# A change to a kernel

A Trainium2 kernel in raw Bass. Each change is traced through the code before it is run; then its result is given, and at the end why.

## The inputs

From the reference program:

~~~python
kernel_name = 'mk_audio_tower_d1_tok_audfeat256_r4_5b3251'
~~~

The reference program's inputs, by name, type and shape:

~~~text
x: float32 [16, 256, 64]
L0_tok_w: float32 [5, 1, 64]
L0_tok_b: float32 [64]
L0_tok_gamma: float32 [64]
L0_tok_beta: float32 [64]
L0_tok_alpha: float32 [64]
L0_attn_rotations: float32 [1, 64, 4, 4]
L0_attn_norm1_g: float32 [64]
L0_attn_norm1_b: float32 [64]
L0_attn_q_w: float32 [64, 64]
L0_attn_kv_w: float32 [64, 128]
L0_attn_norm2_g: float32 [64]
L0_attn_norm2_b: float32 [64]
L0_attn_fc1_w: float32 [64, 256]
L0_attn_fc1_b: float32 [256]
L0_attn_fc2_w: float32 [256, 64]
L0_attn_fc2_b: float32 [64]
L0_ffn_Wr: float32 [64, 8]
L0_ffn_W1s: float32 [64, 256]
L0_ffn_b1s: float32 [256]
L0_ffn_W2s: float32 [256, 64]
L0_ffn_b2s: float32 [64]
L0_ffn_W1p: float32 [8, 64, 256]
L0_ffn_b1p: float32 [8, 256]
L0_ffn_W2p: float32 [8, 256, 64]
L0_ffn_b2p: float32 [8, 64]
~~~

## The kernel

This version passes the check below.

~~~python
from contextlib import ExitStack
import numpy as np
import concourse.bass as bass
from concourse import mybir
F32 = mybir.dt.float32
F16 = mybir.dt.float16
U32 = mybir.dt.uint32
ALU = mybir.AluOpType
ACT = mybir.ActivationFunctionType
AX = mybir.AxisListType.X
P = 128
C = 64
E = 8
FF = 256
NB, T2 = 16, 256
T = T2 // 2
GN_EPS = 1e-3
LN_EPS = 1e-5
TAPS = 5
HASHES, BUCKETS, HEADS = 4, 8, 8
M = HASHES * BUCKETS
GB = 4
GROUPS = NB // GB
TOK = GB * T
PAIRS = E // 2
CHUNKS = 2 + 2 * E
STEPS = CHUNKS // 2
MASKED = float(2.0 ** 100)
TINY = 1e-30
FULL = 8192.0
STAGE_SLOTS = 18
STAGE_AT = (0, 10, 20, 30)
MOE_RATE = 2
STEP_SLOT = [2 * k + 3 for k in range(STEPS - 1)] + [CHUNKS]
Z_SLOT = [STEP_SLOT[2 + 2 * j] for j in range(PAIRS)]
MBC_SLOT = {4: (0, 1), 5: (2, 3)}
LAST = CHUNKS + 1
MOE_STRIDE = CHUNKS
def schedule():
    order, tick, turn = [], 0, 0
    turns = [[(g, turn - MOE_STRIDE * g) for g in range(GROUPS) if 0 <= turn - MOE_STRIDE * g <= LAST]
             for turn in range(MOE_STRIDE * (GROUPS - 1) + LAST + 1)]
    while turn < len(turns):
        stages = [(g, tick - STAGE_AT[g]) for g in range(GROUPS) if 0 <= tick - STAGE_AT[g] < STAGE_SLOTS]
        order += [("head", g, slot) for g, slot in stages]
        for k in range(MOE_RATE if stages or tick < STAGE_AT[-1] else 1):
            if turn < len(turns) and all(tick >= STAGE_AT[g] + STAGE_SLOTS for g, _ in turns[turn]):
                order += [("moe", g, slot) for g, slot in turns[turn]]
                turn += 1
            if k == 0:
                order += [("stage", g, slot) for g, slot in stages]
        tick += 1
    return order
ORDER = schedule()
def expert(n):
    return (n - 2) // 4 * 2 + (n - 2) % 2
def part(n):
    return (n - 2) // 2 % 2
def columns(sections):
    at, starts = 0, {}
    for name, width in sections:
        starts[name] = at
        at += width
    return starts, at
STEM, N_STEM = columns([("conv_w", TAPS * C), ("conv_b", C), ("gamma", C), ("beta", C), ("alpha", C), ("fc2_b", C)])
EARLY, N_EARLY = columns([
    ("b1p", 2 * E), ("b1s", 2), ("fc1_b", 2), ("b2p", PAIRS), ("b2s", 1), ("g1", 1), ("b1", 1), ("g2", 1), ("b2", 1),
    ("q", C), ("rot", 16), ("fc1", FF), ("wr", E), ("kv", 2 * C),
    ("ident", P), ("fold", C), ("hmask", HEADS), ("vmask", 2 * C), ("pri", BUCKETS), ("iota", E), ("sel", PAIRS * P),
    ("kcol", 1)])
LATE, N_LATE = columns([("w1s", FF), ("w1p", E * FF), ("fc2", 2 * C), ("w2s", 2 * C), ("w2p", E * 2 * C)])
def constants():
    p = np.arange(P)[:, None]
    hmask = np.zeros((P, HEADS), np.float32)
    hmask[:C] = p[:C] // 8 == np.arange(HEADS)
    hmask[C] = 1.0
    chan = np.arange(C)[None, :]
    kcol = np.zeros((P, 1), np.float32)
    kcol[C], kcol[C + 1] = MASKED, -MASKED
    return {
        "ident": np.eye(P),
        "fold": np.tile(np.eye(C), (2, 1)),
        "hmask": hmask,
        "vmask": np.concatenate([p // M + 4 * h == chan // 8 for h in range(2)], 1),
        "pri": np.tile(8.0 - np.arange(BUCKETS), (P, 1)),
        "iota": np.tile(np.arange(E), (P, 1)),
        "sel": np.concatenate([(p % 8 == 2 * j + np.arange(P)[None, :] // C) & (p < 16) for j in range(PAIRS)], 1),
        "kcol": kcol,
    }
def build(nc, xp, stem_d, early_d, late_d, out):
    (WQ, WROT, WFC1, WR, W1S, W1P), NW = (0, 64, 96, 352, 360, 616), 616 + E * FF
    SEGS = [(WQ, C), (WROT, 32), (WFC1, FF), (WR, E), (W1S, FF), (W1P, E * FF)]
    HEAD = 4
    ctx = ExitStack()
    with ctx:
        def sb(name, shape, dt=F32):
            return ctx.enter_context(nc.sbuf_tensor(name, shape, dt))
        def ring(name, shape, dt=F32):
            pair = [sb(f"{name}{k}", shape, dt) for k in range(2)]
            return lambda g: pair[g % 2]
        stem = sb("stem", [P, N_STEM])
        early = sb("early", [P, N_EARLY])
        late = sb("late", [P, N_LATE])
        ident16 = sb("ident16", [P, P], F16)
        sel16 = sb("sel16", [16, PAIRS, P], F16)
        ones_mean = sb("ones_mean", [P, P])
        ones_row = sb("ones_row", [1, P])
        nhalf = sb("nhalf", [P, 8])
        x_taps = sb("x_taps", [P, GROUPS, GB, TAPS * C])
        prod = sb("prod", [P, GB, TAPS * C])
        y_all = sb("y_all", [P, NB, C])
        wall = sb("wall", [P, WR])
        w_hi = sb("w_hi", [P, NW], F16)
        w_lo = sb("w_lo", [P, NW], F16)
        w_amax = sb("w_amax", [P, 6])
        w_max = sb("w_max", [P, 6])
        w_some = sb("w_some", [P, 6])
        w_pow = sb("w_pow", [P, 6])
        w_scale = sb("w_scale", [P, 6])
        w_inv = sb("w_inv", [P, 6])
        inv_q = sb("inv_q", [P, 1])
        inv_r = sb("inv_r", [P, 1])
        gb1 = sb("gb1", [C, C + 1])
        kaug = sb("kaug", [C + 2, C + 1])
        vaug = sb("vaug", [C + 2, C])
        bq = sb("bq", [C, 1])
        brot = sb("brot", [1, GB, HASHES, 2, 4])
        bfc1 = sb("bfc1", [P, 2])
        ysum = ring("ysum", [P, GB])
        yc = ring("yc", [P, GB, C])
        ysq = ring("ysq", [P, GB, C])
        sqs = ring("sqs", [P, GB])
        gve = ring("gve", [P, GB])
        grstd = ring("grstd", [P, GB])
        h1 = ring("h1", [P, GB, C])
        st = ring("st", [P, 3, GB, 6])
        mv = ring("mv", [P, 3, GB, 2])
        vv1 = ring("vv1", [P, 2, GB])
        rr1 = ring("rr1", [P, 2, GB])
        vv2 = ring("vv2", [P, GB])
        rr2 = ring("rr2", [P, GB])
        vv3 = ring("vv3", [P, GB])
        rr3 = ring("rr3", [P, GB])
        xhat = ring("xhat", [P, GB, C + 1])
        xa = ring("xa", [P, GB, C])
        xs1 = ring("xs1", [P, GB, 2, C], F16)
        xT1 = ring("xT1", [P, TOK], F16)
        qT = ring("qT", [C + 1, TOK])
        rmax = ring("rmax", [P, GB * HASHES])
        req = ring("req", [P, GB * HASHES, BUCKETS])
        rfirst = ring("rfirst", [P, GB * HASHES])
        oh = ring("oh", [P, GB, M])
        cnt = ring("cnt", [P, 1])
        rcnt = ring("rcnt", [P, 1])
        pooled = ring("pooled", [P, C + 2])
        pT = ring("pT", [C + 2, GB, 4, M])
        kbd = ring("kbd", [C + 1, GB, HEADS, M])
        vbd = ring("vbd", [P, GB, 2, P])
        smax = ring("smax", [P, GB * HEADS])
        sexp = ring("sexp", [P, GB * HEADS, M])
        eT = ring("eT", [P, GB * 2, P])
        rden = ring("rden", [P, GB, HEADS])
        r = ring("r", [P, GB, C])
        rb = ring("rb", [P, GB, C])
        yhat = ring("yhat", [P, GB, C])
        xs2 = ring("xs2", [P, GB, 2, C], F16)
        xT2 = ring("xT2", [P, TOK], F16)
        fg = ring("fg", [P, 2, TOK])
        h2 = ring("h2", [P, GB, C])
        xf = ring("xf", [P, GB, C])
        xs3 = ring("xs3", [P, GB, 2, C], F16)
        xT3 = ring("xT3", [P, TOK], F16)
        v8 = sb("v8", [P, GB, 8])
        i8 = sb("i8", [P, GB, 8], U32)
        oh2 = sb("oh2", [P, GB, 2, E])
        dlt = sb("dlt", [P, GB])
        th = sb("th", [P, GB])
        tw = sb("tw", [P, GB, 2])
        mask = sb("mask", [P, GB, E])
        ms = sb("ms", [P, GB, 2, E], F16)
        maskT = sb("maskT", [16, TOK], F16)
        mbc = sb("mbc", [P, PAIRS, TOK])
        g_ring = sb("g_ring", [P, 4, TOK])
        zt = sb("zt", [P, 2, TOK])
        zsum = ring("zsum", [P, TOK])
        ot = ring("ot", [P, GB, C])
        def bank(name, shape):
            return ctx.enter_context(nc.psum_tensor(name, shape, F32))
        H = bank("H", [P, 2, 512])
        Y = bank("Y", [P, 2, 512])
        S = bank("S", [P, 2, 512])
        Tb = bank("Tb", [P, 512])
        Ub = bank("Ub", [P, 512])
        U16 = Ub[:, :].bitcast(F16)
        names = """
            x_in0 x_in1 x_in2 x_in3 stem_in early_in late_in static pool_step prep_step
            gained gb1 misc_ps misc consts16 amax_head amax_rest wmax_head wmax_rest scale_head scale_rest
            hi_head hi_rest lo_head lo_rest conv0 conv_rest
            stage_step ysum mean yc ysq sqs var gve grstd vv1 rr1 xhat xh1 xl1 xt1_ps xT1 q_ps qT rot_ps
            oh pool_ps pooled pt_ps pT kv_ps kvbd scores ssub sexp et_ps eT pv_ps r rb
            vv2 rr2 yhat yh yl xt2_ps xT2 fc1_ps fg fc2_ps h2 vv3 rr3 xf xh3 xl3 xt3_ps xT3
            moe_step router best th_in th ms maskt_ps maskT mbc_ps mbc
            mm1 gelu mm2 zsum_init z zadd folded ot stored0 stored1 stored2 stored3
        """.split()
        s = {n: ctx.enter_context(nc.semaphore(n)) for n in names}
        class Chain:
            def __init__(self, eng, sem):
                self.eng, self.sem, self.n = eng, sem, 0
            def link(self, ins):
                self.n += 1
                ins.then_inc(self.sem, 1)
                self.eng.wait_ge(self.sem, self.n)
        def bc(ap, axis, shape):
            return ap.unsqueeze(axis).to_broadcast(shape)
        def sec(name, n, rows=P):
            return early[0:rows, EARLY[name]:EARLY[name] + n]
        def stem_row(name):
            return bc(stem[:, STEM[name]:STEM[name] + C], 1, [P, GB, C])
        def seg_src(k):
            at, n = SEGS[k]
            if k < 3:
                return wall[:, at:at + n]
            return sec("wr", n) if k == 3 else late[:, LATE["w1s" if k == 4 else "w1p"]:][:, 0:n]
        def late_w(name, *dims):
            return late[:, LATE[name]:LATE[name] + int(np.prod(dims)) * C]
        fc2w = late_w("fc2", 2).rearrange("p (c d) -> p c d", d=C)
        w2s = late_w("w2s", 2).rearrange("p (c d) -> p c d", d=C)
        w2p = late_w("w2p", E, 2).rearrange("p (e c d) -> p e c d", e=E, d=C)
        CW = stem[:, STEM["conv_w"]:STEM["conv_w"] + TAPS * C]
        stored = [s[f"stored{g}"] for g in range(GROUPS)]
        x_in = [s[f"x_in{g}"] for g in range(GROUPS)]
        XROW = xp.shape[1] * C
        block = ctx.enter_context(nc.Block())
        @block.sync
        def _(sp):
            for g in range(GROUPS):
                src = bass.AP(xp.tensor, g * GB * XROW, [[2 * C, P], [XROW, GB], [1, TAPS * C]])
                sp.dma_start(x_taps[:, g, :, :], src).then_inc(x_in[g], 16)
                if g == 0:
                    sp.dma_start(late[:, :], late_d).then_inc(s["late_in"], 16)
            for g in range(GROUPS):
                sp.wait_ge(s["ot"], g + 1)
                sp.dma_start(out[GB * g:GB * g + GB].rearrange("b t c -> t b c"), ot(g)[:, :, :]).then_inc(stored[g], 16)
            for g in range(GROUPS):
                sp.wait_ge(stored[g], 16)
        @block.gpsimd
        def _(pool):
            chain = Chain(pool, s["pool_step"])
            for ap, value in [(ones_mean[:, :], 1.0 / (T * C)), (nhalf[:, :], -0.5), (ones_row[:, :], 1.0),
                              (vaug[:, :], 0.0), (kaug[:, :], 0.0)] + [d for g in range(2) for d in (
                                  (xhat(g)[:, :, C:C + 1], 1.0), (qT(g)[C:C + 1, :], 1.0), (pooled(g)[:, C + 1:C + 2], 1.0))]:
                chain.link(pool.memset(ap, value))
            pool.sem_inc(s["static"], 1)
            def conv_piece(g, k):
                if k == 0:
                    pool.wait_ge(s["stem_in"], 16)
                    pool.wait_ge(x_in[g], 16)
                if k < 5:
                    tap = slice(C * k, C * k + C)
                    chain.link(pool.tensor_tensor(prod[:, :, tap], x_taps[:, g, :, tap], bc(CW[:, tap], 1, [P, GB, C]), ALU.mult))
                elif k < 7:
                    a, b, n = ((0, 128, 128), (0, 64, 64))[k - 5]
                    chain.link(pool.tensor_tensor(prod[:, :, a:a + n], prod[:, :, a:a + n], prod[:, :, b:b + n], ALU.add))
                elif k == 7:
                    chain.link(pool.tensor_tensor(prod[:, :, 0:64], prod[:, :, 0:64], prod[:, :, 256:320], ALU.add))
                else:
                    ins = pool.tensor_tensor(y_all[:, GB * g:GB * g + GB, :], prod[:, :, 0:64], stem_row("conv_b"), ALU.add)
                    ins.then_inc(s["conv_rest"], 1)
                    pool.wait_ge(s["conv_rest"], g)
            def rsqrt(ready, out_ap, in_ap, exponent, done, g):
                pool.wait_ge(s[ready], g + 1)
                pool.tensor_tensor(out_ap, in_ap, exponent, ALU.pow).then_inc(s[done], 1)
            def split_low(xs, full, high, done, g):
                pool.wait_ge(s[high], g + 1)
                pool.tensor_tensor(xs[:, :, 1, :], full, xs[:, :, 0, :], ALU.subtract).then_inc(s[done], 1)
            def moe(g, slot):
                for j in range(PAIRS):
                    if slot == Z_SLOT[j]:
                        if j == 0:
                            pool.wait_ge(s["zsum_init"], g + 1)
                        else:
                            pool.wait_ge(s["zadd"], PAIRS * g + j)
                        pool.wait_ge(s["z"], PAIRS * g + j + 1)
                        pool.tensor_tensor(zsum(g)[:, :], zsum(g)[:, :], zt[:, j % 2, :], ALU.add).then_inc(s["zadd"], 1)
            def stage(g, slot):
                if slot == 3:
                    rsqrt("gve", grstd(g)[:, :], gve(g)[:, :], nhalf[:, 0:GB], "grstd", g)
                elif slot == 4:
                    rsqrt("vv1", rr1(g)[:, :, :], vv1(g)[:, :, :], nhalf[:, :].rearrange("p (k b) -> p k b", k=2), "rr1", g)
                elif slot == 5:
                    split_low(xs1(g), xhat(g)[:, :, 0:C], "xh1", "xl1", g)
                elif slot == 6:
                    chain.link(pool.tensor_tensor(rb(g)[:, :, :], h1(g)[:, :, :], stem_row("fc2_b"), ALU.add))
                elif slot == 12:
                    rsqrt("vv2", rr2(g)[:, :], vv2(g)[:, :], nhalf[:, 0:GB], "rr2", g)
                elif slot == 13:
                    split_low(xs2(g), yhat(g)[:, :, :], "yh", "yl", g)
                elif slot == 14:
                    pool.tensor_tensor(rb(g)[:, :, :], rb(g)[:, :, :], r(g)[:, :, :], ALU.add).then_inc(s["rb"], 1)
                elif slot == 15:
                    rsqrt("vv3", rr3(g)[:, :], vv3(g)[:, :], nhalf[:, 0:GB], "rr3", g)
                elif slot == 16:
                    split_low(xs3(g), xf(g)[:, :, :], "xh3", "xl3", g)
            def maxima(lo, hi, ready, done):
                pool.wait_ge(s[ready], 1)
                pool.partition_all_reduce(w_max[:, lo:hi], w_amax[:, lo:hi], P, bass.bass_isa.ReduceOp.max).then_inc(s[done], 1)
            maxima(0, HEAD, "amax_head", "wmax_head")
            pieces = [(g, k) for g in range(1, GROUPS) for k in range(9)]
            for part_, g, slot in ORDER:
                if part_ == "head":
                    continue
                (moe if part_ == "moe" else stage)(g, slot)
                if part_ == "stage" and pieces:
                    conv_piece(*pieces.pop(0))
                    if g == 0 and slot < 3:
                        conv_piece(*pieces.pop(0))
                        conv_piece(*pieces.pop(0))
                if (part_, g, slot) == ("stage", 0, 8):
                    maxima(HEAD, 6, "amax_rest", "wmax_rest")
        @block.scalar
        def _(act):
            act.dma_start(stem[:, :], stem_d).then_inc(s["stem_in"], 16)
            act.dma_start(early[:, :], early_d).then_inc(s["early_in"], 16)
            def high_parts(lo, hi, scaled, done):
                act.wait_ge(s[scaled], 1)
                for k in range(lo, hi):
                    at, n = SEGS[k]
                    ins = act.activation(w_hi[:, at:at + n], seg_src(k), ACT.Copy, scale=w_scale[:, k:k + 1])
                ins.then_inc(s[done], 1)
            def copy(ready, out_ap, in_ap, done, g):
                act.wait_ge(s[ready], g + 1)
                act.activation(out_ap, in_ap, ACT.Copy).then_inc(s[done], 1)
            def moe(g, slot):
                if slot < CHUNKS:
                    n = CHUNKS * g + slot
                    act.wait_ge(s["mm1"], n + 1)
                    if n >= 4:
                        act.wait_ge(s["mm2"], (n - 4) // 2 + 1)
                    shared = slot < 2
                    col = EARLY["b1s"] + slot if shared else EARLY["b1p"] + 2 * expert(slot) + part(slot)
                    act.activation(g_ring[:, n % 4, :], H[:, n % 2, :], ACT.Gelu, bias=early[:, col:col + 1],
                                   scale=w_inv[:, 4:5] if shared else w_inv[:, 5:6]).then_inc(s["gelu"], 1)
                if slot == 1:
                    act.wait_ge(s["th_in"], g + 1)
                    act.activation(th[:, :], dlt[:, :], ACT.Tanh, scale=inv_r[:, 0:1]).then_inc(s["th"], 1)
                if slot == 3:
                    copy("maskt_ps", maskT[:, :], U16[0:16, 0:TOK], "maskT", g)
                for j in MBC_SLOT.get(slot, ()):
                    if g > 0:
                        act.wait_ge(s["z"], PAIRS * (g - 1) + j + 1)
                    act.wait_ge(s["mbc_ps"], PAIRS * g + j + 1)
                    act.activation(mbc[:, j, :], S[:, j % 2, :], ACT.Copy).then_inc(s["mbc"], 1)
                if slot == STEP_SLOT[0] + 1:
                    if g >= 2:
                        act.wait_ge(s["folded"], g - 1)
                    act.wait_ge(s["mm2"], STEPS * g + 1)
                    act.activation(zsum(g)[:, :], Y[:, 0, :], ACT.Identity, bias=sec("b2s", 1)).then_inc(s["zsum_init"], 1)
            def stage(g, slot):
                if slot == 1:
                    act.wait_ge(s["yc"], g + 1)
                    act.activation(ysq(g)[:, :, :], yc(g)[:, :, :], ACT.Square).then_inc(s["ysq"], 1)
                elif slot == 5:
                    copy("xhat", xs1(g)[:, :, 0, :], xhat(g)[:, :, 0:C], "xh1", g)
                elif slot == 8:
                    copy("pt_ps", pT(g)[:, :, :, :], Tb[0:C + 2, 0:P].rearrange("c (b m) -> c b m", b=GB).unsqueeze(2)
                         .to_broadcast([C + 2, GB, 4, M]), "pT", g)
                elif slot == 10:
                    act.wait_ge(s["ssub"], g + 1)
                    act.activation(sexp(g)[:, :, :], sexp(g)[:, :, :], ACT.Exp).then_inc(s["sexp"], 1)
                elif slot == 11:
                    copy("et_ps", eT(g)[:, :, :].rearrange("p a b -> p (a b)"), S[:, :, :].rearrange("p a b -> p (a b)"),
                         "eT", g)
                elif slot == 13:
                    copy("yhat", xs2(g)[:, :, 0, :], yhat(g)[:, :, :], "yh", g)
                elif slot == 16:
                    copy("xf", xs3(g)[:, :, 0, :], xf(g)[:, :, :], "xh3", g)
            def head(g, slot):
                if slot == 6:
                    copy("xt1_ps", xT1(g)[:, :], U16[:, 0:TOK], "xT1", g)
                elif slot == 7:
                    act.wait_ge(s["q_ps"], g + 1)
                    act.activation(qT(g)[0:C, :], S[0:C, 0, :], ACT.Identity, bias=bq[:, 0:1],
                                   scale=inv_q[0:C, 0:1]).then_inc(s["qT"], 1)
                elif slot == 14:
                    copy("xt2_ps", xT2(g)[:, :], U16[:, 0:TOK], "xT2", g)
                elif slot == 15:
                    for c in range(2):
                        act.wait_ge(s["fc1_ps"], 2 * g + c + 1)
                        act.activation(fg(g)[:, c, :], S[:, c, :], ACT.Gelu, bias=bfc1[:, c:c + 1],
                                       scale=w_inv[:, 2:3]).then_inc(s["fg"], 1)
                elif slot == 17:
                    if g >= 2:
                        act.wait_ge(s["mm1"], CHUNKS * (g - 1))
                    copy("xt3_ps", xT3(g)[:, :], U16[:, 0:TOK], "xT3", g)
            for part_, g, slot in ORDER:
                {"head": head, "stage": stage, "moe": moe}[part_](g, slot)
                if (part_, g, slot) == ("stage", 0, 1):
                    high_parts(0, HEAD, "scale_head", "hi_head")
                if (part_, g, slot) == ("stage", 0, 8):
                    high_parts(HEAD, 6, "scale_rest", "hi_rest")
        @block.vector
        def _(dve):
            prep = Chain(dve, s["prep_step"])
            chain = Chain(dve, s["stage_step"])
            mchain = Chain(dve, s["moe_step"])
            def maxima(lo, hi, done):
                for k in range(lo, hi):
                    ins = dve.tensor_reduce(w_amax[:, k:k + 1], seg_src(k), AX, ALU.max, apply_absolute_value=True)
                ins.then_inc(s[done], 1)
            def scales(lo, hi, ready, done):
                dve.wait_ge(s[ready], 1)
                prep.link(dve.tensor_scalar(w_some[:, lo:hi], w_max[:, lo:hi], TINY, None, ALU.max))
                prep.link(dve.tensor_scalar(w_pow[:, lo:hi].bitcast(U32), w_some[:, lo:hi].bitcast(U32), 0x7F800000, None,
                                            ALU.bitwise_and))
                prep.link(dve.tensor_scalar(w_inv[:, lo:hi], w_pow[:, lo:hi], 1.0 / FULL, None, ALU.mult))
                dve.reciprocal(w_scale[:, lo:hi], w_inv[:, lo:hi]).then_inc(s[done], 1)
                dve.wait_ge(s[done], 1)
            def low_parts(lo, hi, high, done):
                dve.wait_ge(s[high], 1)
                for k in range(lo, hi):
                    at, n = SEGS[k]
                    ins = dve.scalar_tensor_tensor(w_lo[:, at:at + n], seg_src(k), w_scale[:, k:k + 1],
                                                   w_hi[:, at:at + n], ALU.mult, ALU.subtract)
                ins.then_inc(s[done], 1)
            def conv_first():
                q = sexp(0)[:, :, :].rearrange("p a m -> p (a m)")
                q = q[:, 0:GB * TAPS * C - GB * C].rearrange("p (b n) -> p b n", b=GB)
                taps = x_taps[:, 0, :, :]
                y = y_all[:, 0:GB, :]
                dve.wait_ge(s["stem_in"], 16)
                dve.wait_ge(x_in[0], 16)
                dve.tensor_tensor(y, taps[:, :, 256:320], bc(CW[:, 256:320], 1, [P, GB, C]), ALU.mult)
                prep.link(dve.tensor_tensor(q, taps[:, :, 0:256], bc(CW[:, 0:256], 1, [P, GB, 4 * C]), ALU.mult))
                dve.tensor_tensor(q[:, :, 0:128], q[:, :, 0:128], q[:, :, 128:256], ALU.add)
                prep.link(dve.tensor_tensor(y, y, stem_row("conv_b"), ALU.add))
                prep.link(dve.tensor_tensor(q[:, :, 0:64], q[:, :, 0:64], q[:, :, 64:128], ALU.add))
                dve.tensor_tensor(y, y, q[:, :, 0:64], ALU.add).then_inc(s["conv0"], 1)
                dve.wait_ge(s["conv0"], 1)
            def stats(k, src, g):
                for b in range(GB):
                    ins = dve.bn_stats(st(g)[:, k, b, :], src[:, b, :])
                chain.link(ins)
                for b in range(GB):
                    ins = dve.bn_aggr(mv(g)[:, k, b, :], st(g)[:, k, b, :])
                chain.link(ins)
            def normalise(k, dst, src, rstd, g):
                for b in range(GB):
                    ins = dve.tensor_scalar(dst[:, b, 0:C], src[:, b, :], mv(g)[:, k, b, 0:1], rstd[:, b:b + 1],
                                            ALU.subtract, ALU.mult)
                return ins
            def moe(g, slot):
                if slot == 0:
                    dve.wait_ge(s["router"], g + 1)
                    for b in range(GB):
                        ins = dve.max(v8[:, b, :], Tb[:, E * b:E * b + E])
                    mchain.link(ins)
                    dve.tensor_tensor(dlt[:, :], v8[:, :, 1], v8[:, :, 0], ALU.subtract).then_inc(s["th_in"], 1)
                    for b in range(GB):
                        ins = dve.max_index(i8[:, b, :], v8[:, b, :], Tb[:, E * b:E * b + E])
                    ins.then_inc(s["best"], 1)
                    dve.wait_ge(s["best"], g + 1)
                    mchain.link(dve.tensor_tensor(
                        oh2[:, :, :, :], sec("iota", E).unsqueeze(1).unsqueeze(1).to_broadcast([P, GB, 2, E]),
                        i8[:, :, 0:2].unsqueeze(3).to_broadcast([P, GB, 2, E]), ALU.is_equal))
                elif slot == 2:
                    dve.wait_ge(s["th"], g + 1)
                    dve.tensor_scalar(tw[:, :, 0], th[:, :], -0.5, 0.5, ALU.mult, ALU.add)
                    mchain.link(dve.tensor_scalar(tw[:, :, 1], th[:, :], 0.5, 0.5, ALU.mult, ALU.add))
                    mchain.link(dve.tensor_tensor(oh2[:, :, :, :], oh2[:, :, :, :],
                                                  tw[:, :, :].unsqueeze(3).to_broadcast([P, GB, 2, E]), ALU.mult))
                    mchain.link(dve.tensor_tensor(mask[:, :, :], oh2[:, :, 0, :], oh2[:, :, 1, :], ALU.add))
                    mchain.link(dve.tensor_copy(ms[:, :, 0, :], mask[:, :, :]))
                    dve.tensor_tensor(ms[:, :, 1, :], mask[:, :, :], ms[:, :, 0, :], ALU.subtract).then_inc(s["ms"], 1)
                for j in range(PAIRS):
                    if slot == Z_SLOT[j]:
                        dve.wait_ge(s["mm2"], STEPS * g + 3 + 2 * j)
                        dve.wait_ge(s["mbc"], PAIRS * g + j + 1)
                        if PAIRS * g + j >= 2:
                            dve.wait_ge(s["zadd"], PAIRS * g + j - 1)
                        dve.scalar_tensor_tensor(zt[:, j % 2, :], Y[:, (j + 1) % 2, :],
                                                 early[:, EARLY["b2p"] + j:EARLY["b2p"] + j + 1],
                                                 mbc[:, j, :], ALU.add, ALU.mult).then_inc(s["z"], 1)
                if slot == LAST:
                    dve.wait_ge(s["folded"], g + 1)
                    if g >= 2:
                        dve.wait_ge(stored[g - 2], 16)
                    dve.tensor_tensor(ot(g)[:, :, :], Y[:, 1, 0:GB * C].rearrange("p (b c) -> p b c", b=GB), h2(g)[:, :, :],
                                      ALU.add).then_inc(s["ot"], 1)
            def stage(g, slot):
                y = y_all[:, GB * g:GB * g + GB, :]
                hashed = [P, GB * HASHES, BUCKETS]
                if slot == 0:
                    if g > 0:
                        dve.wait_ge(s["conv_rest"], g)
                    if g >= 2:
                        dve.wait_ge(s["xT3"], g - 1)
                    dve.tensor_reduce(ysum(g)[:, :], y, AX, ALU.add).then_inc(s["ysum"], 1)
                elif slot == 2:
                    dve.wait_ge(s["ysq"], g + 1)
                    dve.tensor_reduce(sqs(g)[:, :], ysq(g)[:, :, :], AX, ALU.add).then_inc(s["sqs"], 1)
                elif slot == 4:
                    dve.wait_ge(s["grstd"], g + 1)
                    for b in range(GB):
                        ins = dve.scalar_tensor_tensor(yc(g)[:, b, :], yc(g)[:, b, :], grstd(g)[:, b:b + 1],
                                                       stem[:, STEM["gamma"]:STEM["gamma"] + C], ALU.mult, ALU.mult)
                    chain.link(ins)
                    chain.link(dve.tensor_tensor(yc(g)[:, :, :], yc(g)[:, :, :], stem_row("beta"), ALU.add))
                    chain.link(dve.scalar_tensor_tensor(ysq(g)[:, :, :], yc(g)[:, :, :], 0.0, stem_row("alpha"),
                                                        ALU.min, ALU.mult))
                    chain.link(dve.scalar_tensor_tensor(h1(g)[:, :, :], yc(g)[:, :, :], 0.0, ysq(g)[:, :, :],
                                                        ALU.max, ALU.add))
                    stats(0, h1(g), g)
                    dve.tensor_scalar(vv1(g)[:, 0, :], mv(g)[:, 0, :, 1], LN_EPS, None, ALU.add)
                    dve.tensor_scalar(vv1(g)[:, 1, :], mv(g)[:, 0, :, 1], 1.0 + LN_EPS, LN_EPS ** 2, ALU.mult,
                                      ALU.add).then_inc(s["vv1"], 1)
                elif slot == 5:
                    dve.wait_ge(s["rr1"], g + 1)
                    normalise(0, xhat(g), h1(g), rr1(g)[:, 1, :], g).then_inc(s["xhat"], 1)
                    normalise(0, xa(g), h1(g), rr1(g)[:, 0, :], g)
                elif slot == 6:
                    dve.wait_ge(s["rot_ps"], g + 1)
                    rot = Tb[:, 0:GB * M].rearrange("p (a i) -> p a i", i=BUCKETS)
                    chain.link(dve.tensor_reduce(rmax(g)[:, :], rot, AX, ALU.max))
                    chain.link(dve.tensor_tensor(req(g)[:, :, :], rot, bc(rmax(g)[:, :], 2, hashed), ALU.is_equal))
                    chain.link(dve.tensor_tensor(req(g)[:, :, :], req(g)[:, :, :], bc(sec("pri", BUCKETS), 1, hashed), ALU.mult))
                    chain.link(dve.tensor_reduce(rfirst(g)[:, :], req(g)[:, :, :], AX, ALU.max))
                    dve.tensor_tensor(oh(g)[:, :, :].rearrange("p b (h i) -> p (b h) i", i=BUCKETS), req(g)[:, :, :],
                                      bc(rfirst(g)[:, :], 2, hashed), ALU.is_equal).then_inc(s["oh"], 1)
                elif slot == 7:
                    dve.wait_ge(s["pool_ps"], g + 1)
                    chain.link(dve.tensor_scalar(cnt(g)[:, :], Ub[:, C:C + 1], 1.0, None, ALU.max))
                    chain.link(dve.reciprocal(rcnt(g)[:, :], cnt(g)[:, :]))
                    dve.tensor_scalar(pooled(g)[:, 0:C + 1], Ub[:, 0:C + 1], rcnt(g)[:, 0:1], None, ALU.mult).then_inc(
                        s["pooled"], 1)
                elif slot == 9:
                    dve.wait_ge(s["kv_ps"], g + 1)
                    dve.tensor_tensor(
                        kbd(g)[:, :, :, :], Ub[0:C + 1, 0:P].rearrange("p (b m) -> p b m", b=GB).unsqueeze(2).to_broadcast(
                            [C + 1, GB, HEADS, M]),
                        sec("hmask", HEADS, C + 1).unsqueeze(1).unsqueeze(3).to_broadcast([C + 1, GB, HEADS, M]), ALU.mult)
                    dve.tensor_tensor(
                        vbd(g)[:, :, :, 0:C], Ub[:, P:P + GB * C].rearrange("p (b c) -> p b c", b=GB).unsqueeze(2).to_broadcast(
                            [P, GB, 2, C]),
                        sec("vmask", 2 * C).rearrange("p (k c) -> p k c", k=2).unsqueeze(1).to_broadcast(
                            [P, GB, 2, C]), ALU.mult).then_inc(s["kvbd"], 1)
                elif slot == 10:
                    dve.wait_ge(s["scores"], g + 1)
                    sc = S[:, :, :].rearrange("p a (b m) -> p (a b) m", m=M)
                    chain.link(dve.tensor_reduce(smax(g)[:, :], sc, AX, ALU.max))
                    dve.tensor_tensor(sexp(g)[:, :, :], sc, bc(smax(g)[:, :], 2, [P, GB * HEADS, M]), ALU.subtract).then_inc(
                        s["ssub"], 1)
                elif slot == 12:
                    dve.wait_ge(s["pv_ps"], g + 1)
                    pv = Tb[:, :].rearrange("p (b c) -> p b c", b=GB)
                    chain.link(dve.reciprocal(rden(g)[:, :, :], pv[:, :, C:2 * C:8]))
                    chain.link(dve.tensor_tensor(
                        r(g)[:, :, :].rearrange("p b (h d) -> p b h d", h=HEADS),
                        pv[:, :, 0:C].rearrange("p b (h d) -> p b h d", h=HEADS),
                        rden(g)[:, :, :].unsqueeze(3).to_broadcast([P, GB, HEADS, 8]), ALU.mult))
                    dve.tensor_tensor(r(g)[:, :, :], r(g)[:, :, :], xa(g)[:, :, :], ALU.add).then_inc(s["r"], 1)
                    dve.wait_ge(s["r"], g + 1)
                    stats(1, r(g), g)
                    dve.tensor_scalar(vv2(g)[:, :], mv(g)[:, 1, :, 1], LN_EPS, None, ALU.add).then_inc(s["vv2"], 1)
                elif slot == 13:
                    dve.wait_ge(s["rr2"], g + 1)
                    normalise(1, yhat(g), r(g), rr2(g), g).then_inc(s["yhat"], 1)
                elif slot == 15:
                    dve.wait_ge(s["fc2_ps"], g + 1)
                    dve.wait_ge(s["rb"], g + 1)
                    dve.tensor_tensor(h2(g)[:, :, :], Tb[:, 0:GB * C].rearrange("p (b c) -> p b c", b=GB), rb(g)[:, :, :],
                                      ALU.add).then_inc(s["h2"], 1)
                    dve.wait_ge(s["h2"], g + 1)
                    stats(2, h2(g), g)
                    dve.tensor_scalar(vv3(g)[:, :], mv(g)[:, 2, :, 1], LN_EPS, None, ALU.add).then_inc(s["vv3"], 1)
                elif slot == 16:
                    dve.wait_ge(s["rr3"], g + 1)
                    normalise(2, xf(g), h2(g), rr3(g), g).then_inc(s["xf"], 1)
            def head(g, slot):
                if slot == 1:
                    dve.wait_ge(s["mean"], g + 1)
                    dve.tensor_tensor(yc(g)[:, :, :], y_all[:, GB * g:GB * g + GB, :], bc(Ub[:, 0:GB], 2, [P, GB, C]),
                                      ALU.subtract).then_inc(s["yc"], 1)
                elif slot == 3:
                    dve.wait_ge(s["var"], g + 1)
                    dve.tensor_scalar(gve(g)[:, :], Tb[:, 0:GB], GN_EPS, None, ALU.add).then_inc(s["gve"], 1)
            conv_first()
            dve.wait_ge(s["early_in"], 16)
            dve.tensor_scalar(gb1[:, 0:C], sec("ident", C, C), sec("g1", 1, C), None, ALU.mult)
            dve.tensor_copy(gb1[:, C:C + 1], sec("b1", 1, C)).then_inc(s["gb1"], 1)
            wrot = wall[:, WROT:WROT + 32].rearrange("p (h k i) -> p h k i", h=HASHES, k=2)
            rot_in = sec("rot", 16).rearrange("p (h i) -> p h i", h=HASHES)
            dve.tensor_scalar(wall[:, WQ:WQ + C], sec("q", C), sec("g1", 1), None, ALU.mult)
            dve.tensor_scalar(wrot[:, :, 0, :], rot_in, sec("g1", 1), None, ALU.mult)
            dve.tensor_scalar(wrot[:, :, 1, :], rot_in, sec("g1", 1), -1.0, ALU.mult, ALU.mult)
            prep.link(dve.tensor_scalar(wall[:, WFC1:WFC1 + FF], sec("fc1", FF), sec("g2", 1), None, ALU.mult))
            maxima(0, HEAD, "amax_head")
            for part_, g, slot in ORDER:
                {"head": head, "stage": stage, "moe": moe}[part_](g, slot)
                if (part_, g) != ("stage", 0):
                    continue
                if slot == 0:
                    scales(0, HEAD, "wmax_head", "scale_head")
                    dve.tensor_scalar(inv_q[:, :], w_inv[:, 0:1], 8.0 ** -0.5, None, ALU.mult)
                    dve.tensor_scalar(inv_r[:, :], w_inv[:, 3:4], 0.5, None, ALU.mult)
                    dve.wait_ge(s["misc_ps"], 1)
                    dve.wait_ge(s["static"], 1)
                    misc = Y[:, 0, :]
                    dve.tensor_copy(kaug[0:C + 1, 0:C], misc[0:C + 1, 0:C])
                    dve.tensor_copy(kaug[C:C + 2, C:C + 1], early[C:C + 2, EARLY["kcol"]:EARLY["kcol"] + 1])
                    dve.tensor_copy(vaug[0:C + 1, :], misc[0:C + 1, C:2 * C])
                    dve.tensor_scalar(bq[:, :], misc[0:C, 128:129], 8.0 ** -0.5, None, ALU.mult)
                    for k, sign in enumerate((1.0, -1.0)):
                        dve.tensor_scalar(brot[:, :, :, k, :], misc[0:1, 130:146].rearrange("p (h i) -> p h i", h=HASHES)
                                          .unsqueeze(1).to_broadcast([1, GB, HASHES, 4]), w_scale[0:1, 1:2], sign,
                                          ALU.mult, ALU.mult)
                    dve.tensor_tensor(bfc1[:, :], misc[:, 146:148], sec("fc1_b", 2), ALU.add).then_inc(s["misc"], 1)
                if slot == 2:
                    dve.tensor_copy(sel16[:, :, :].rearrange("p j k -> p (j k)"), sec("sel", PAIRS * P, 16))
                    for k in range(2):
                        dve.tensor_copy(vbd(k)[:, :, :, C:2 * C], sec("vmask", 2 * C).rearrange("p (k c) -> p k c", k=2)
                                        .unsqueeze(1).to_broadcast([P, GB, 2, C]))
                    dve.tensor_copy(ident16[:, :], sec("ident", P)).then_inc(s["consts16"], 1)
                if slot == 3:
                    low_parts(0, HEAD, "hi_head", "lo_head")
                if slot == 4:
                    dve.wait_ge(s["late_in"], 16)
                    maxima(HEAD, 6, "amax_rest")
                if slot == 8:
                    scales(HEAD, 6, "wmax_rest", "scale_rest")
                if slot == 11:
                    low_parts(HEAD, 6, "hi_rest", "lo_rest")
        @block.tensor
        def _(pe):
            ident = sec("ident", P)
            held = {}
            def take(*banks):
                for b in banks:
                    if b in held:
                        pe.wait_ge(*held[b])
            def lend(b, sem, value):
                held[b] = (s[sem], value)
            def split_product(out_ap, at, n, rhs):
                pe.matmul(out_ap, w_hi[:, at:at + n], rhs, start=True, stop=False)
                return pe.matmul(out_ap, w_lo[:, at:at + n], rhs, start=False, stop=True)
            def transposes(xs, low, done, g):
                take("U")
                pe.wait_ge(s[low], g + 1)
                for b in range(GB):
                    ins = pe.transpose(U16[:, P * b:P * b + P], xs[:, b, :, :].rearrange("p k c -> p (k c)"), ident16[:, :])
                ins.then_inc(s[done], 1)
            def moe(g, slot):
                if slot == 0:
                    take("T")
                    pe.wait_ge(s["xT3"], g + 1)
                    for b in range(GB):
                        pe.matmul(Tb[:, E * b:E * b + E], xT3(g)[:, P * b:P * b + P], w_hi[:, WR:WR + E], start=True, stop=False)
                        ins = pe.matmul(Tb[:, E * b:E * b + E], xT3(g)[:, P * b:P * b + P], w_lo[:, WR:WR + E],
                                        start=False, stop=True)
                    ins.then_inc(s["router"], 1)
                    lend("T", "best", g + 1)
                if slot < CHUNKS:
                    n = CHUNKS * g + slot
                    if n >= 2:
                        pe.wait_ge(s["gelu"], n - 1)
                    at = W1S + P * slot if slot < 2 else W1P + FF * expert(slot) + P * part(slot)
                    split_product(H[:, n % 2, :], at, P, xT3(g)[:, :]).then_inc(s["mm1"], 1)
                for k in range(STEPS):
                    if slot == STEP_SLOT[k]:
                        j = (k - 1) // 2
                        bank_ = 0 if k == 0 else (j + 1) % 2
                        opens = k == 0 or k % 2 == 1
                        if k == 0 and g > 0:
                            pe.wait_ge(s["z"], PAIRS * g)
                        elif k == 1 and g > 0:
                            pe.wait_ge(s["ot"], g)
                        elif k == 3:
                            pe.wait_ge(s["zsum_init"], g + 1)
                        elif k > 3 and opens:
                            pe.wait_ge(s["z"], PAIRS * g + j - 1)
                        pe.wait_ge(s["gelu"], CHUNKS * g + 2 * k + 2)
                        for half in range(2):
                            n = 2 * k + half
                            w = w2s[:, half, :] if k == 0 else w2p[:, expert(n), part(n), :]
                            ins = pe.matmul(Y[C * half:C * half + C, bank_, :], w, g_ring[:, (CHUNKS * g + n) % 4, :],
                                            start=opens, stop=(k == 0 or not opens), skip_group_check=True)
                        ins.then_inc(s["mm2"], 1)
                if slot == 3:
                    take("U")
                    pe.wait_ge(s["ms"], g + 1)
                    for b in range(GB):
                        ins = pe.transpose(U16[0:16, P * b:P * b + P], ms[:, b, :, :].rearrange("p k e -> p (k e)"), ident16[:, :])
                    ins.then_inc(s["maskt_ps"], 1)
                    lend("U", "maskT", g + 1)
                for j in MBC_SLOT.get(slot, ()):
                    take(f"S{j % 2}")
                    pe.wait_ge(s["maskT"], g + 1)
                    pe.matmul(S[:, j % 2, :], sel16[:, j, :], maskT[:, :], start=True, stop=True).then_inc(s["mbc_ps"], 1)
                    lend(f"S{j % 2}", "mbc", PAIRS * g + j + 1)
                if slot == LAST:
                    pe.wait_ge(s["zadd"], PAIRS * (g + 1))
                    for b in range(GB):
                        ins = pe.matmul(Y[:, 1, C * b:C * b + C], zsum(g)[:, P * b:P * b + P], sec("fold", C),
                                        start=True, stop=True)
                    ins.then_inc(s["folded"], 1)
            def stage(g, slot):
                if slot == 0:
                    take("U")
                    pe.wait_ge(s["ysum"], g + 1)
                    pe.matmul(Ub[:, 0:GB], ones_mean[:, :], ysum(g)[:, :], start=True, stop=True).then_inc(s["mean"], 1)
                    lend("U", "yc", g + 1)
                elif slot == 2:
                    take("T")
                    pe.wait_ge(s["sqs"], g + 1)
                    pe.matmul(Tb[:, 0:GB], ones_mean[:, :], sqs(g)[:, :], start=True, stop=True).then_inc(s["var"], 1)
                    lend("T", "gve", g + 1)
                elif slot == 5:
                    transposes(xs1(g), "xl1", "xt1_ps", g)
                    lend("U", "xT1", g + 1)
                elif slot == 6:
                    take("S0", "T")
                    pe.wait_ge(s["xT1"], g + 1)
                    pe.matmul(Tb[:, 0:GB * M], ones_row[:, :], brot[:, :, :, :, :].rearrange("p b h k i -> p (b h k i)"),
                              start=True, stop=False, skip_group_check=True)
                    for b in range(GB):
                        for w in (w_hi, w_lo):
                            ins = pe.matmul(Tb[:, M * b:M * b + M], xT1(g)[:, P * b:P * b + P], w[:, WROT:WROT + M],
                                            start=False, stop=(w is w_lo), skip_group_check=True)
                    ins.then_inc(s["rot_ps"], 1)
                    lend("T", "oh", g + 1)
                    split_product(S[0:C, 0, :], WQ, C, xT1(g)[:, :]).then_inc(s["q_ps"], 1)
                    lend("S0", "qT", g + 1)
                elif slot == 7:
                    take("U")
                    pe.wait_ge(s["oh"], g + 1)
                    for b in range(GB):
                        ins = pe.matmul(Ub[M * b:M * b + M, 0:C + 1], oh(g)[:, b, :], xhat(g)[:, b, :], start=True, stop=True,
                                        tile_position=(0, M * b))
                    ins.then_inc(s["pool_ps"], 1)
                    lend("U", "pooled", g + 1)
                elif slot == 8:
                    take("T")
                    pe.wait_ge(s["pooled"], g + 1)
                    pe.transpose(Tb[0:C + 2, 0:P], pooled(g)[:, :], ident).then_inc(s["pt_ps"], 1)
                    lend("T", "pT", g + 1)
                elif slot == 9:
                    take("U")
                    pe.wait_ge(s["pT"], g + 1)
                    pe.matmul(Ub[0:C + 1, 0:P], kaug[:, :], pT(g)[:, :, 0, :], start=True, stop=True)
                    for b in range(GB):
                        ins = pe.matmul(Ub[:, P + C * b:P + C * b + C], pT(g)[:, b, :, :].rearrange("c h m -> c (h m)"),
                                        vaug[:, :], start=True, stop=True)
                    ins.then_inc(s["kv_ps"], 1)
                    lend("U", "kvbd", g + 1)
                elif slot == 10:
                    take("S0", "S1")
                    pe.wait_ge(s["kvbd"], g + 1)
                    pe.wait_ge(s["qT"], g + 1)
                    for b in range(GB):
                        ins = pe.matmul(S[:, b // 2, 256 * (b % 2):256 * (b % 2) + 256], qT(g)[:, P * b:P * b + P],
                                        kbd(g)[:, b, :, :].rearrange("p h m -> p (h m)"), start=True, stop=True)
                    ins.then_inc(s["scores"], 1)
                    lend("S0", "ssub", g + 1)
                    lend("S1", "ssub", g + 1)
                elif slot == 11:
                    take("S0", "S1")
                    pe.wait_ge(s["sexp"], g + 1)
                    for k in range(2 * GB):
                        ins = pe.transpose(S[:, k // 4, P * (k % 4):P * (k % 4) + P],
                                           sexp(g)[:, 4 * k:4 * k + 4, :].rearrange("p h m -> p (h m)"), ident)
                    ins.then_inc(s["et_ps"], 1)
                    lend("S0", "eT", g + 1)
                    lend("S1", "eT", g + 1)
                elif slot == 12:
                    take("T")
                    pe.wait_ge(s["eT"], g + 1)
                    for b in range(GB):
                        for half in range(2):
                            ins = pe.matmul(Tb[:, P * b:P * b + P], eT(g)[:, 2 * b + half, :], vbd(g)[:, b, half, :],
                                            start=(half == 0), stop=(half == 1))
                    ins.then_inc(s["pv_ps"], 1)
                    lend("T", "r", g + 1)
                elif slot == 13:
                    transposes(xs2(g), "yl", "xt2_ps", g)
                    lend("U", "xT2", g + 1)
                elif slot == 14:
                    pe.wait_ge(s["xT2"], g + 1)
                    for c in range(2):
                        take(f"S{c}")
                        split_product(S[:, c, :], WFC1 + P * c, P, xT2(g)[:, :]).then_inc(s["fc1_ps"], 1)
                        lend(f"S{c}", "fg", 2 * g + c + 1)
                elif slot == 15:
                    take("T")
                    pe.wait_ge(s["fg"], 2 * (g + 1))
                    for b in range(GB):
                        for c in range(2):
                            ins = pe.matmul(Tb[:, C * b:C * b + C], fg(g)[:, c, P * b:P * b + P], fc2w[:, c, :],
                                            start=(c == 0), stop=(c == 1))
                    ins.then_inc(s["fc2_ps"], 1)
                    lend("T", "h2", g + 1)
                elif slot == 16:
                    transposes(xs3(g), "xl3", "xt3_ps", g)
                    lend("U", "xT3", g + 1)
            misc = Y[:, 0, :]
            pe.wait_ge(s["early_in"], 16)
            pe.wait_ge(s["gb1"], 1)
            pe.matmul(misc[0:C + 1, 0:2 * C], gb1[:, :], sec("kv", 2 * C, C), start=True, stop=True)
            pe.matmul(misc[0:C, 128:129], sec("q", C, C), sec("b1", 1, C), start=True, stop=True)
            pe.matmul(misc[0:1, 130:146], sec("b1", 1, C), sec("rot", 16, C), start=True, stop=True)
            for c in range(2):
                ins = pe.matmul(misc[:, 146 + c:147 + c], early[0:C, EARLY["fc1"] + P * c:EARLY["fc1"] + P * c + P],
                                sec("b2", 1, C), start=True, stop=True)
            ins.then_inc(s["misc_ps"], 1)
            pe.wait_ge(s["static"], 1)
            for part_, g, slot in ORDER:
                if (part_, g, slot) == ("stage", 0, 5):
                    pe.wait_ge(s["consts16"], 1)
                    pe.wait_ge(s["misc"], 1)
                    pe.wait_ge(s["lo_head"], 1)
                if (part_, g, slot) == ("moe", 0, 0):
                    pe.wait_ge(s["lo_rest"], 1)
                    pe.wait_ge(s["late_in"], 16)
                if part_ != "head":
                    (moe if part_ == "moe" else stage)(g, slot)
def lay_out(a):
    def both(w):
        return np.tile(w.reshape(C, -1), (2, 1))
    def everywhere(v):
        return np.tile(v.reshape(1, -1), (P, 1))
    def by_feature(w):
        return w.reshape(-1, P, C).transpose(1, 0, 2).reshape(P, -1)
    parts = {
        "conv_w": everywhere(a["L0_tok_w"]), "conv_b": everywhere(a["L0_tok_b"]), "gamma": everywhere(a["L0_tok_gamma"]),
        "beta": everywhere(a["L0_tok_beta"]), "alpha": everywhere(a["L0_tok_alpha"]), "fc2_b": everywhere(a["L0_attn_fc2_b"]),
        "b1p": a["L0_ffn_b1p"].reshape(-1, P).T, "b1s": a["L0_ffn_b1s"].reshape(-1, P).T,
        "fc1_b": a["L0_attn_fc1_b"].reshape(-1, P).T, "b2p": a["L0_ffn_b2p"].reshape(-1, P).T,
        "b2s": np.pad(a["L0_ffn_b2s"], (0, C))[:, None],
        "g1": both(a["L0_attn_norm1_g"]), "b1": both(a["L0_attn_norm1_b"]),
        "g2": both(a["L0_attn_norm2_g"]), "b2": both(a["L0_attn_norm2_b"]),
        "q": both(a["L0_attn_q_w"]), "rot": both(a["L0_attn_rotations"]), "fc1": both(a["L0_attn_fc1_w"]),
        "wr": both(a["L0_ffn_Wr"]), "kv": both(a["L0_attn_kv_w"]),
        "w1s": both(a["L0_ffn_W1s"]), "w1p": both(a["L0_ffn_W1p"].transpose(1, 0, 2)),
        "fc2": by_feature(a["L0_attn_fc2_w"]), "w2s": by_feature(a["L0_ffn_W2s"]), "w2p": by_feature(a["L0_ffn_W2p"]),
        **constants(),
    }
    packed = {name: np.ascontiguousarray(np.concatenate([np.asarray(parts[k], np.float32) for k in starts], 1))
              for name, starts in (("stem", STEM), ("early", EARLY), ("late", LATE))}
    return {"xp": np.pad(a["x"], ((0, 0), (1, 2), (0, 0))), **packed}
def kernel(**inputs):
    import concourse.bacc as bacc
    from concourse.bass_utils import run_bass_kernel_spmd
    nc = bacc.Bacc("TRN2", target_bir_lowering=False, num_devices=1)
    arrays, aps = {}, []
    laid = lay_out({k: np.asarray(v) for k, v in inputs.items()})
    for name in ("xp", "stem", "early", "late"):
        arrays[f"in_{name}_dram"] = laid[name]
        aps.append(nc.dram_tensor(f"in_{name}_dram", laid[name].shape, F32, kind="ExternalInput").ap())
    out = nc.dram_tensor("out_0_dram", (NB, T, C), F32, kind="ExternalOutput").ap()
    build(nc, *aps, out)
    r = run_bass_kernel_spmd(nc, [arrays], core_ids=[0])
    return r.results[0]["out_0_dram"]
~~~

## The check

Each version is built for the chip and then run in the instruction-level simulator with its race detector on. The run must end, and the outputs must be finite and agree with the reference within bounds. A version can fail by a data race, a semaphore race, a deadlock, NaN or inf, wrong values, a read of memory that it has not written, or a refusal by the build. The simulator fills memory that was never written with NaN and refuses most reads of bytes that still belong to an earlier tile.

## Change 1, to the kernel above

~~~diff
--- before.py
+++ after.py
@@ -29,7 +29,7 @@
 TINY = 1e-30
 FULL = 8192.0
 STAGE_SLOTS = 18
-STAGE_AT = (0, 10, 20, 30)
+STAGE_AT = (0, 20, 40, 60)
 MOE_RATE = 2
 STEP_SLOT = [2 * k + 3 for k in range(STEPS - 1)] + [CHUNKS]
 Z_SLOT = [STEP_SLOT[2 + 2 * j] for j in range(PAIRS)]
@@ -44,7 +44,7 @@
         stages = [(g, tick - STAGE_AT[g]) for g in range(GROUPS) if 0 <= tick - STAGE_AT[g] < STAGE_SLOTS]
         order += [("head", g, slot) for g, slot in stages]
         for k in range(MOE_RATE if stages or tick < STAGE_AT[-1] else 1):
-            if turn < len(turns) and all(tick >= STAGE_AT[g] + STAGE_SLOTS for g, _ in turns[turn]):
+            if turn < len(turns) and tick >= 80:
                 order += [("moe", g, slot) for g, slot in turns[turn]]
                 turn += 1
             if k == 0:
~~~

### Trace

1. The diff, hunk by hunk.
   - `STAGE_AT` goes from (0, 10, 20, 30) to (0, 20, 40, 60). It moves the stage/head entries of `ORDER` on every engine, and with them the stage and head uses of the two-deep rings and of banks U, T, S.
   - The MoE gate goes from "tick >= STAGE_AT[g] + STAGE_SLOTS for each group in the turn" to `tick >= 80`. It moves every "moe" entry of `ORDER`: H, Y, `g_ring`, `mbc`, `zsum`, `ot`, and semaphores `mm1`, `gelu`, `mm2`, `z`, `ot`. No buffer, shape or semaphore is added.

2. New `ORDER`. Group g occupies ticks 20g to 20g+17: 0-17, 20-37, 40-57, 60-77. Stages no longer overlap. CHUNKS = 18, LAST = 19, so `turns` has 18*3+19+1 = 74 entries. Below tick 80 `turn` stays 0; from tick 80 `stages` is empty and 80 < 60 is false, so one turn is issued per tick, ticks 80 to 153. The loop ends. Every engine therefore has all four groups' stage and head entries before its first moe entry.

3. Are the convolution pieces still in time? There are 27 on Pool. Group 0's 18 stage slots pop 18, and slots 0, 1, 2 pop two more each: 24. Group 1's slots 0, 1, 2 pop the last 3. Group 1's nine pieces and group 2's nine are finished in group 0's stages; group 3's last falls at tick 22. DVE needs `conv_rest` >= 3 at tick 60. This closes.

4. Do the one-time hooks still fire in order? They key on ("stage", 0, ...) and ("moe", 0, 0). Group 0 runs slots 0-17 in the same sequence. `maxima(HEAD, 6)` on Pool follows stage 8, `scales` on DVE follows slot 8, `low_parts` slot 11. The PE wait on `lo_rest` now comes after group 3, later than before but with its producers in group 0. Stage reads of `w_hi`/`w_lo` use segments 0-2, covered by `lo_head`. `fc2w` at slot 15 is read behind DVE's `late_in` wait at slot 4, through the later chain r, yhat, yl, fg. This closes.

5. Group 0 and group 1 guards: ACT's `if g >= 2` at slot 17 is skipped, so `xT3` reaches 1 at tick 17 and 2 at tick 37. DVE's slot 0 wait for group 2, `s["xT3"], g - 1`, needs 1: met.

6. Does anything in group 2's stages need MoE work of group 0? The ACT head has, at slot 17:
   `if g >= 2: act.wait_ge(s["mm1"], CHUNKS * (g - 1))`.
   For g = 2 that is `mm1` >= 18, at tick 57. `mm1` is incremented only in PE's `moe`, by `split_product(H[:, n % 2, :], ...).then_inc(s["mm1"], 1)`, once for each slot 0-17. In the earlier order group 0's turns began at tick 18, two per tick, so all eighteen were in PE's stream by tick 26, ahead of tick 37. Now the first one sits at tick 80.

7. Can PE reach tick 80 while ACT stands at tick 57? At group 2 slot 16 PE does `lend("U", "xT3", g + 1)`, so U is held on `xT3` >= 3. Group 3 slot 0 at tick 60 does `take("U")`, that is `wait_ge(xT3, 3)`. The third increment of `xT3` comes from `copy("xt3_ps", xT3(g)[:, :], ..., "xT3", g)`, which is behind ACT's wait in the same queue. So ACT waits for PE's moe matmuls, and PE waits for ACT's copy. Cycle found.

8. Would it break without that bank loan? Yes: `mm1` for n >= 2 needs `gelu` >= n-1, issued by ACT's `moe`, also behind the blocked wait; at most two increments could arrive against 18.

9. The other engines: DVE passes group 3 slot 0 (`xT3` >= 2), then its head slot 1 waits `mean` >= 4, which PE never issues. Pool stops at group 3 slot 3 on `gve`. SP waits for `ot` >= 1. Nothing breaks the cycle.

10. Does a data fault come earlier? DVE writes `h2(2)` at tick 55 over `h2(0)`, still wanted by moe 0 at LAST. That would give wrong values, but that read is never reached. The `xT3(0)` overwrite is exactly what the blocked wait holds off. Other ring reuse by group 2, such as `fg` and `xs3`, follows the same completed group 0 chain (`fc2_ps`, `h2`, `xt3_ps`). No unordered pair appears before tick 57.

11. Weighing: the wait cycle between ACT and PE holds on every schedule, and the `h2` loss lies beyond it. The forecast is a deadlock in group 2's last slot.

Verdict before the run: it deadlocks (chance of passing: 1 in 100).

### Result

The version deadlocked.

~~~text
DeadlockException: Deadlock detected!
simulate(): machine quiescent with 21 timeline(s) still parked — deadlock:
  core 0 I-1069: parked on SemWait { wait: SyncWait { sync_type: semaphore, id: 129, ant_name: Some("mean"), wait_mode: sem_ge_imm, wait_value: Some(4), wait_reg: None }, receive_overhead_ns: 7 }
  core 0 I-1655: parked on SemWait { wait: SyncWait { sync_type: semaphore, id: 178, ant_name: Some("xT3"), wait_mode: sem_ge_imm, wait_value: Some(3), wait_reg: None }, receive_overhead_ns: 12 }
  core 0 I-210: parked on SemWait { wait: SyncWait { sync_type: semaphore, id: 134, ant_name: Some("gve"), wait_mode: sem_ge_imm, wait_value: Some(4), wait_reg: None }, receive_overhead_ns: 35 }
[cut]
~~~

## Trying a fix

Steps 6 and 7 found it; step 9 matches `mean` 4 (DVE) and `gve` 4 (Pool); `xT3` 3 is PE's bank loan. ACT's line is likely cut. Four-deep `xT3` replaces its `mm1` wait; step 10's `h2` needs the same.

~~~diff
--- before.py
+++ after.py
@@ -96,7 +96,7 @@
         def sb(name, shape, dt=F32):
             return ctx.enter_context(nc.sbuf_tensor(name, shape, dt))
-        def ring(name, shape, dt=F32):
-            pair = [sb(f"{name}{k}", shape, dt) for k in range(2)]
-            return lambda g: pair[g % 2]
+        def ring(name, shape, dt=F32, depth=2):
+            slots = [sb(f"{name}{k}", shape, dt) for k in range(depth)]
+            return lambda g: slots[g % depth]
         stem = sb("stem", [P, N_STEM])
         early = sb("early", [P, N_EARLY])
@@ -167,8 +167,8 @@
         xT2 = ring("xT2", [P, TOK], F16)
         fg = ring("fg", [P, 2, TOK])
-        h2 = ring("h2", [P, GB, C])
+        h2 = ring("h2", [P, GB, C], depth=GROUPS)
         xf = ring("xf", [P, GB, C])
         xs3 = ring("xs3", [P, GB, 2, C], F16)
-        xT3 = ring("xT3", [P, TOK], F16)
+        xT3 = ring("xT3", [P, TOK], F16, depth=GROUPS)
         v8 = sb("v8", [P, GB, 8])
         i8 = sb("i8", [P, GB, 8], U32)
@@ -390,6 +390,4 @@
                                        scale=w_inv[:, 2:3]).then_inc(s["fg"], 1)
                 elif slot == 17:
-                    if g >= 2:
-                        act.wait_ge(s["mm1"], CHUNKS * (g - 1))
                     copy("xt3_ps", xT3(g)[:, :], U16[:, 0:TOK], "xT3", g)
             for part_, g, slot in ORDER:
~~~

No stage then waits on MoE work, and each group keeps its own `xT3` and `h2`, the only stage buffers that MoE reads. Four extra buffers of 1024 bytes per partition raise the total from about 182,800 to 186,900 bytes, below roughly 208 KiB. The other two-deep rings stay guarded by the `xT3` wait at DVE slot 0. The remaining risk is an ordering that the removed wait supplied elsewhere; none shows in the queues, so a pass is likely. Chance of passing: 91 in 100.

The patched version passed the check.

The run confirms that both hunks of the change pass with `xT3` and `h2` four deep and the `mm1` wait removed; the patched version was not run on a chip. The patch cures the fault and gives up 4096 bytes per partition. The `h2` depth was not tested alone. ACT's wait on `mm1` is not among the printed lines; that ACT stands there follows from the code, since the third `xT3` increment is behind that wait in ACT's queue. "The other two-deep rings stay guarded by the `xT3` wait" is too wide: `zsum` is guarded by `folded`, `ot` by `stored`.

## Why change 1 failed

A wait can end only if the increments it needs do not themselves depend on what the waiting engine issues later. The rule follows from in-order engine queues and the code's semaphores. Before the change, group 0's `mm1` matmuls stood in PE's stream ahead of group 2's last slot, so ACT's wait could end and protect `xT3`; `h2` was protected by DVE's own order, in which group 0's LAST turn came before group 2's slot 15, together with the waits that DVE passed between the two.

A chip would hang too: the Trainium skill's page on debugging hangs names unsatisfiable semaphore waits as a cause.

The trace in hindsight. The forecast was right, by the real cause, and steps 6 and 7 decided it. The counts recompute: 74 turns over ticks 80 to 153, 24 convolution pieces in group 0 and three more by tick 22, and at most two `mm1` increments without the blocked `gelu`. Step 10's second fault lay behind the deadlock: removing the wait alone would have left group 0's LAST turn, at tick 99, to read an `h2(0)` overwritten at tick 55. In the patched version each group has its own `h2`. No run shows that fault as a failure.

To carry over. When a shared issue order is re-timed, list each wait inside one phase whose increment lives in another, here `mm1` at head slot 17, and check that the increments needed, and whatever stands before them in the producer's stream, depend on nothing that the waiting engine issues after that wait. Check ring reuse that rests on one engine's program order and its waits in between, such as `h2`, against the same new ticks; if a whole phase now runs first, the buffers it hands over need one slot per group.
